# A change to a kernel

A Trainium2 kernel in raw Bass. Each change is traced through the code before it is run; then its result is given, and at the end why.

## The inputs

From the reference program:

~~~python
kernel_name = 'mk_xattn_ffn_d1_seqx_r4_2ed512'
~~~

The reference program's inputs, by name, type and shape:

~~~text
x: float32 [128, 128, 256]
ctx_1024: float32 [128, 128, 256]
L0_xattn_Wq: float32 [256, 256]
L0_xattn_Wk: float32 [256, 256]
L0_xattn_Wv: float32 [256, 256]
L0_xattn_Wo: float32 [256, 256]
L0_ffn_shared_up: float32 [2, 128, 256]
L0_ffn_shared_down: float32 [2, 256, 128]
L0_ffn_routed_up: float32 [16, 128, 256]
L0_ffn_routed_down: float32 [16, 256, 128]
L0_ffn_router_w: float32 [16, 256]
~~~

## The kernel

This version passes the check below.

~~~python
import concourse.bass as bass
from concourse import mybir
from contextlib import ExitStack
F32 = mybir.dt.float32
F32R = mybir.dt.float32r
BF16 = mybir.dt.bfloat16
F16 = mybir.dt.float16
ALU = mybir.AluOpType
ACT = mybir.ActivationFunctionType
AX = mybir.AxisListType
P = 128
B, S, E = 128, 128, 256
KC = E // P
NH, HD = 16, 16
GT = 4
G = B // GT
T = GT * P
NSH, NRT, TOPK, EH = 2, 16, 4, 128
NX = NSH + NRT
VP = HD + 1
VW = 3 * VP
NP3 = 3
HC = NH // KC
TERMS = [(0, 0), (0, 1), (0, 2), (1, 0), (1, 1), (2, 0)]
SROWS = len(TERMS) * HD
STACK_DMAS = len(TERMS) + NP3
SCALE = 1.0 / HD ** 0.5
EPS = 1e-5
ORDER = """
S0 U1 X0 ROUTE- d d LN1+ TA0 TB0 GT- u PV0 u XN+ OT0 u d OP0 d u
S1 u X1 d d TA1 u TB1 u PV1 d XT2_0 XT+ u d OT1 XD+ RT0 OP1 Q0+ Q1+
S2 u X2 d d TA2 u TB2 u CTX+ PV2 d XT2_1 u d OT2 RT1 OP2 K0+ K1+
S3 u X3 d d TA3 u TB3 u PV3 d XT2_2 u d OT3 RT2 V0+ OP3 V1+ d d XT2_3 FE RT3 FIN U0
""".split()
def steps():
    up, down, out = 2, 0, []
    for w in ORDER:
        if w == "u":
            out.append(("UP", up, -1))
            up += 1
        elif w == "d":
            out.append(("DN", down, -1))
            down += 1
        elif w in ("FE", "FIN"):
            out.append((w, 0, -1))
        elif w in ("U0", "U1"):
            out.append(("UP", int(w[1]), -int(w[1])))
        else:
            far = {"+": 1, "-": -1}.get(w[-1], 0)
            w = w.rstrip("+-")
            name, n = (w, 0) if w in ("CTX", "GT", "LN1", "XN", "XT", "XD", "ROUTE") else (w[:-1].rstrip("_"), int(w[-1]))
            out.append((name, n, far))
    assert up == NX and down == NX
    return out
STEP = steps()
FRONT = [e for e in STEP if e[2] == 1]
PROLOGUE = [(name, n, 0) for name, n, _ in FRONT]
FIRST = [e for e in STEP if e[2] != -1]
LAST = [e for e in STEP if e[2] != 1]
DRAIN = [e for e in STEP if e[2] == -1]
QBANK, VBANK = 0, 0
BANKS_OF = {"K": lambda n: [n], "V": lambda n: [VBANK + n], "XT": lambda n: [0, 1], "Q": lambda n: [QBANK + n],
            "S": lambda n: [0, 1, 2, 3], "TA": lambda n: [0, 1], "TB": lambda n: [2, 3], "PV": lambda n: [0, 1],
            "OT": lambda n: [2], "OP": lambda n: [3], "XT2": lambda n: [2], "RT": lambda n: [3],
            "GT": lambda n: [2], "FIN": lambda n: [0, 1]}
def uses(stages, b):
    return [(name, n) for name, n, _ in stages if name in BANKS_OF and b in BANKS_OF[name](n)]
class Uses:
    def __init__(self, stages, before):
        self.order = [uses(stages, b) for b in range(4)]
        self.before = before
    def nth(self, b, stage, n):
        return self.before[b] + self.order[b].index((stage, n)) + 1
def fills(*lists):
    return [sum(len(uses(x, b)) for x in lists) for b in range(4)]
def program(nc, x, ctx_t, wq, wk, wv, wo, sup, sdn, rup, rdn, rw, parts_dram, out):
    es = ExitStack()
    with es:
        def sb(name, shape, dt=F32):
            return es.enter_context(nc.sbuf_tensor(name, shape, dt))
        def sem(name):
            return es.enter_context(nc.semaphore(name))
        ident = sb("ident", [P, P])
        neg_half = sb("neg_half", [P, GT])
        sel = sb("sel", [P, NRT], F32R)
        self32 = sb("self32", [P, NRT])
        wp = [sb(f"wp{k}", [P, 4, KC, E], F32R) for k in "hl"]
        wu = [sb(f"wu{k}", [P, KC, NX, EH], F32R) for k in "hl"]
        wd = [sb(f"wd{k}", [P, NX, E], F32R) for k in "hl"]
        wr = sb("wr", [P, KC, NRT])
        xin = sb("xin", [P, GT, E])
        xy = [sb(f"xy{p}", [P, GT, E]) for p in range(2)]
        cg = sb("cg", [P, KC, T])
        at = [sb(f"at{k}", [P, KC, T], F32R) for k in "hl"]
        xn = sb("xn", [P, 2, E])
        qk = sb("qk", [P, KC, GT, NP3, P], BF16)
        stack = sb("stack", [P, 2, 2, NH, P], BF16)
        rest = sb("rest", [P, 2, T])
        vp = sb("vp", [P, GT, NH, VW], BF16)
        pr = sb("pr", [P, NH, P])
        ph = sb("ph", [P, NH, P], F16)
        pl = sb("pl", [P, NH, P], F16)
        od = sb("od", [P, NH, VP])
        o = sb("o", [P, NH, HD])
        ot = [sb(f"ot{k}", [P, KC, P], F32R) for k in "hl"]
        xn2 = sb("xn2", [P, E])
        t32 = sb("t32", [P, KC, P])
        x2 = [[sb(f"x2{k}{p}", [P, KC, T], F32R) for k in "hl"] for p in range(2)]
        gt = sb("gt", [P, T], F32R)
        act = sb("act", [P, 3, T])
        hh = sb("hh", [P, 3, T], F32R)
        hl = sb("hl", [P, 3, T], F32R)
        st1, mv1, ve1, rs1 = sb("st1", [P, GT, 6]), sb("mv1", [P, GT, 2]), sb("ve1", [P, GT]), sb("rs1", [P, GT])
        st2, mv2, ve2, rs2 = sb("st2", [P, 6]), sb("mv2", [P, 2]), sb("ve2", [P, 1]), sb("rs2", [P, 1])
        mx, nm, rd = sb("mx", [P, NH]), sb("nm", [P, NH]), sb("rd", [P, NH])
        lg, lm, nlm = sb("lg", [P, GT, NRT]), sb("lm", [P, GT, 8]), sb("nlm", [P, GT])
        rsum, rrec = sb("rsum", [P, GT]), sb("rrec", [P, GT])
        prob = sb("prob", [P, GT, NRT + TOPK])
        top = sb("top", [P, GT, 8])
        struck = sb("struck", [P, GT, NRT + TOPK])
        gate = sb("gate", [P, GT, NRT])
        pad = sb("pad", [P, 1])
        gs = sb("gs", [P, GT, 2 * NRT], F32R)
        A = [es.enter_context(nc.psum_tensor(f"A{b}", [P, 512], F32)) for b in range(4)]
        U = es.enter_context(nc.psum_tensor("U", [P, 512], F32))
        W = es.enter_context(nc.psum_tensor("W", [P, 512], F32))
        FB = [es.enter_context(nc.psum_tensor(f"F{c}", [P, 512], F32)) for c in range(KC)]
        w_in = [sem(f"w_in{k}") for k in range(2)]
        router_in = sem("router_in")
        w_hi = sem("w_hi")
        w_split = sem("w_split")
        const0 = sem("const0")
        const = sem("const")
        sel_set = sem("sel_set")
        dve_const = sem("dve_const")
        pool_set = sem("pool_set")
        x_in, x_res = sem("x_in"), sem("x_res")
        ctx_in = sem("ctx_in")
        stored = sem("stored")
        fillA = [sem(f"fillA{b}") for b in range(4)]
        drainA = [sem(f"drainA{b}") for b in range(4)]
        ctx_hi, ctx_lo = sem("ctx_hi"), sem("ctx_lo")
        hi_part = [sem(f"hi_part{k}") for k in range(2)]
        mid_part = [sem(f"mid_part{k}") for k in range(2)]
        parts = [sem(f"parts{k}") for k in range(2)]
        qk_out = sem("qk_out")
        stacked = [sem(f"stacked{k}") for k in range(2)]
        ln1_st, ln1_mv, ln1_ve, ln1_rs = sem("ln1_st"), sem("ln1_mv"), sem("ln1_ve"), sem("ln1_rs")
        xn_ready, xn_used = sem("xn_ready"), sem("xn_used")
        xt_hi = sem("xt_hi")
        mx_ready, nm_ready, p_hi = sem("mx_ready"), sem("nm_ready"), sem("p_hi")
        od_ready, rd_ready, o_ready, ot_hi = sem("od_ready"), sem("rd_ready"), sem("o_ready"), sem("ot_hi")
        ln2_st, ln2_mv, ln2_ve, ln2_rs = sem("ln2_st"), sem("ln2_mv"), sem("ln2_ve"), sem("ln2_rs")
        xn2_ready, x2_hi, x2_lo = sem("xn2_ready"), sem("x2_hi"), sem("x2_lo")
        rt_step, rt_exp = sem("rt_step"), sem("rt_exp")
        gate_set = sem("gate_set")
        gates = sem("gates")
        KR = 8
        upF, gelu, bcast, gated = sem("up_filled"), sem("gelu_done"), sem("bcast_filled"), sem("w_drained")
        h_hi, h_lo, dn_done = sem("h_hi"), sem("h_lo"), sem("dn_done")
        f_evict = sem("f_evict")
        block = es.enter_context(nc.Block())
        NP = 6
        stage = [pr[:, :, :].rearrange("p a b -> p (a b)"), stack[:, 0, :, :, :].rearrange("p s h t -> p (s h t)").bitcast(F32)]
        def weight_pieces():
            c = "(c p)"
            pieces = [[((k, k * KC * E), w.rearrange(f"{c} n -> p c n", p=P), lambda t, k=k: t[:, k, :, :], (KC, E))
                       for k, w in enumerate((wq, wk, wv, wo))]]
            pieces.append([((0, 0), sup.rearrange(f"{c} s e -> p c (s e)", p=P),
                            lambda t: t[:, :, 0:NSH, :].rearrange("p c s e -> p c (s e)"), (KC, NSH * EH)),
                           ((1, KC * NSH * EH), sdn, lambda t: t[:, 0:NSH, :], (NSH, E))])
            half = NRT // 2
            for k in range(2):
                pieces.append([((0, 0), rup.rearrange(f"{c} r e -> p c r e", p=P)[:, :, k * half:(k + 1) * half, :]
                                .rearrange("p c r e -> p c (r e)"),
                                lambda t, k=k: t[:, :, NSH + k * half:NSH + (k + 1) * half, :]
                                .rearrange("p c r e -> p c (r e)"), (KC, half * EH))])
            for k in range(2):
                pieces.append([((1, 0), rdn[:, k * half:(k + 1) * half, :],
                                lambda t, k=k: t[:, NSH + k * half:NSH + (k + 1) * half, :], (half, E))])
            return pieces
        PIECES = weight_pieces()
        TARGET = [lambda m: wp, lambda m: wd if m else wu, lambda m: wu, lambda m: wu, lambda m: wd, lambda m: wd]
        def staged(n, off, shape):
            a, b = shape
            return stage[n % 2][:, off:off + a * b].rearrange("p (a b) -> p a b", a=a)
        def tiles(ap):
            return ap.rearrange("p (i t) -> p i t", i=GT)
        def wait(eng, s, v):
            if isinstance(v, int) and v <= 0:
                return
            eng.wait_ge(s, v)
        def wait_apart(s, v):
            nc.vector.wait_ge(s, v)
            nc.vector.memset(pad[:, :], 0.0)
        def wait_filled(eng, u, b, stg, n):
            eng.wait_ge(fillA[b], u.nth(b, stg, n))
        def wait_drained(eng, u, b, stg, n):
            eng.wait_ge(drainA[b], u.nth(b, stg, n))
        def wait_free(eng, u, b, stg, n):
            wait(eng, drainA[b], u.nth(b, stg, n) - 1)
        lead, each = fills(PROLOGUE, FIRST), fills(STEP)
        def before(g):
            return [a + (g - 1) * k for a, k in zip(lead, each)]
        def run_steps(eng, stage_parts):
            def walk(stages, g, p, before):
                u = Uses(stages, before)
                for name, n, far in stages:
                    if name in stage_parts:
                        stage_parts[name](g + far, (p + far) % 2, n, u)
            walk(PROLOGUE, 0, 0, [0] * 4)
            walk(FIRST, 0, 0, fills(PROLOGUE))
            walk(STEP, 1, 1, before(1))
            with eng.Fori(0, (G - 4) // 2) as i:
                walk(STEP, i * 2 + 2, 0, before(i * 2 + 2))
                walk(STEP, i * 2 + 3, 1, before(i * 2 + 3))
            walk(STEP, G - 2, 0, before(G - 2))
            walk(LAST, G - 1, 1, before(G - 1))
            walk(DRAIN, G, 0, [a + k for a, k in zip(before(G - 1), fills(LAST))])
        @block.sync
        def _(sp):
            for n in range(NP):
                if n >= 2:
                    sp.wait_ge(w_split, n - 1)
                for (_, off), src, _, shape in PIECES[n]:
                    sp.dma_start(staged(n, off, shape), src).then_inc(w_in[n % 2], 16)
            sp.dma_start(wr[:, :, :], rw.rearrange("(c p) r -> p c r", p=P)).then_inc(router_in, 16)
            def load_x(row):
                sp.dma_start(xin[:, :, :], x[bass.ds(row, GT), :, :].rearrange("b s e -> s b e")).then_inc(x_in, 16)
            def keep_x(p):
                sp.dma_start(xy[p][:, :, :], xin[:, :, :]).then_inc(x_res, 16)
            def load_ctx(token):
                sp.dma_start(cg[:, :, :], ctx_t[:, bass.ds(token, T)].rearrange("(c p) t -> p c t", p=P)).then_inc(ctx_in, 16)
            def store(f, p, u):
                for k in range(2):
                    wait_drained(sp, u, k, "FIN", 0)
                    sp.dma_start(out[bass.ds(f * GT + 2 * k, 2), :, :].rearrange("b s e -> s b e"),
                                 xy[p][:, 2 * k:2 * k + 2, :]).then_inc(stored, 16)
            def next_ctx(g):
                sp.wait_ge(ctx_lo, g)
                load_ctx(g * T)
            def next_x(g, p, normalised=False, load=True):
                if not normalised:
                    sp.wait_ge(xn_ready, g * GT)
                keep_x(p)
                if load:
                    sp.wait_ge(x_res, g * 16)
                    load_x(g * GT)
            def keep_parts(g, p, what):
                for c in range(KC):
                    sp.wait_ge(parts[c], g * 3 + what + 1)
                    sp.dma_start(parts_dram[what][p][c, :, :, :, :, :].rearrange("i q d h t -> (d h) (i q) t"),
                                 qk[:, c, :, :, :].rearrange("p i q t -> p (i q) t")).then_inc(qk_out, 16)
            def load_stack(g, p, i):
                def rows(what, parts_, at_):
                    n = len(parts_) * HD
                    src = parts_dram[what][p][:, i, parts_[0]:parts_[-1] + 1, :, :, :]
                    sp.dma_start(stack[at_ * HD:at_ * HD + n, what, i % 2, :, :].rearrange("r (c h) t -> r c (h t)", c=KC),
                                 src.rearrange("c q d h t -> (q d) c (h t)")).then_inc(stacked[i % 2], 16)
                for k, (q, _) in enumerate(TERMS):
                    rows(0, [q], k)
                k = 0
                while k < len(TERMS):
                    n = 1
                    while k + n < len(TERMS) and TERMS[k + n][1] == TERMS[k][1] + n:
                        n += 1
                    rows(1, [t[1] for t in TERMS[k:k + n]], k)
                    k += n
            def front(g, p):
                keep_parts(g, p, 0)
                keep_parts(g, p, 1)
            def first_stacks(g, p, u=None):
                sp.wait_ge(qk_out, (g + 1) * 2 * KC * 16)
                for i in range(2):
                    if u is not None and STEP.index(("S", 2 + i, 0)) > STEP.index(("K", 0, 1)):
                        wait_filled(sp, u, 3, "S", 2 + i)
                    load_stack(g, p, i)
            def last_stacks(g, p, u):
                for i in range(2):
                    wait_filled(sp, u, 3, "S", i)
                    load_stack(g, p, 2 + i)
            def step(g, p, load=True):
                u = Uses(STEP, before(g))
                last_stacks(g, p, u)
                front(g + 1, 1 - p)
                first_stacks(g + 1, 1 - p, u)
                store(g - 1, 1 - p, u)
                sp.wait_ge(stored, g * 32)
                if load:
                    next_ctx(g + 2)
                next_x(g + 2, 1 - p, normalised=True, load=load)
            load_x(0)
            load_ctx(0)
            next_x(1, 0)
            front(0, 0)
            next_ctx(1)
            first_stacks(0, 0)
            u0 = Uses(FIRST, fills(PROLOGUE))
            last_stacks(0, 0, u0)
            next_x(2, 1)
            front(1, 1)
            next_ctx(2)
            first_stacks(1, 1, u0)
            step(1, 1)
            with sp.Fori(0, (G - 4) // 2) as i:
                step(i * 2 + 2, 0)
                step(i * 2 + 3, 1)
            step(G - 2, 0, load=False)
            u1 = Uses(LAST, before(G - 1))
            last_stacks(G - 1, 1, u1)
            store(G - 2, 0, u1)
            store(G - 1, 1, Uses(DRAIN, [a + k for a, k in zip(before(G - 1), fills(LAST))]))
            sp.wait_ge(stored, 32 * G)
        @block.tensor
        def _(pe):
            mm, tr = nc.tensor.matmul, nc.tensor.transpose
            def three(dst, wh, wl, mh, ml, first=True, last=True):
                passes = [(w(c), m(c)) for c in range(KC) for w, m in ((wh, mh), (wh, ml), (wl, mh))]
                for k, (w, m) in enumerate(passes):
                    ins = mm(dst, w, m, start=first and k == 0, stop=last and k == len(passes) - 1)
                return ins
            def proj(which, c_out):
                return [lambda c, k=k: wp[k][:, which, c, c_out * P:(c_out + 1) * P] for k in range(2)]
            def K(g, p, c, u):
                if c == 0:
                    pe.wait_ge(ctx_hi, g + 1)
                    pe.wait_ge(ctx_lo, g + 1)
                wait_free(pe, u, c, "K", c)
                three(A[c][:, :], *proj(1, c), lambda k: at[0][:, k, :], lambda k: at[1][:, k, :]).then_inc(fillA[c], 1)
            def V(g, p, n, u):
                b = VBANK + n
                wait_free(pe, u, b, "V", n)
                for k in range(2):
                    tok = slice((2 * n + k) * P, (2 * n + k + 1) * P)
                    ins = three(A[b][:, k * E:(k + 1) * E],
                                lambda c: at[0][:, c, tok], lambda c: at[1][:, c, tok],
                                lambda c: wp[0][:, 2, c, :], lambda c: wp[1][:, 2, c, :])
                ins.then_inc(fillA[b], 1)
            def XT(g, p, n, u):
                wait_free(pe, u, 0, "XT", 0)
                wait_free(pe, u, 1, "XT", 0)
                for i in range(GT):
                    pe.wait_ge(xn_ready, g * GT + i + 1)
                    for c in range(KC):
                        ins = tr(A[c][:, i * P:(i + 1) * P], xn[:, i % 2, c * P:(c + 1) * P], ident[:, :])
                        if i == GT - 1:
                            ins.then_inc(fillA[c], 1)
                        if c == KC - 1 and i < GT - 1:
                            ins.then_inc(xn_used, 1)
            def Q(g, p, c, u):
                if c == 0:
                    wait_drained(pe, u, 0, "XT", 0)
                    wait_drained(pe, u, 1, "XT", 0)
                b = QBANK + c
                wait_free(pe, u, b, "Q", c)
                three(A[b][:, :], *proj(0, c), lambda k: at[0][:, k, :], lambda k: at[1][:, k, :]).then_inc(fillA[b], 1)
            def Sc(g, p, i, u):
                pe.wait_ge(stacked[i % 2], (g * 2 + i // 2 + 1) * STACK_DMAS * 16)
                for b in range(4):
                    wait_free(pe, u, b, "S", i)
                    for k in range(4):
                        ins = mm(A[b][:, k * P:(k + 1) * P], stack[0:SROWS, 0, i % 2, 4 * b + k, :],
                                 stack[0:SROWS, 1, i % 2, 4 * b + k, :], start=True, stop=True)
                    ins.then_inc(fillA[b], 1)
            def transposes(u, stg, banks, i):
                for b in banks:
                    wait_free(pe, u, b, stg, i)
                    for k in range(4):
                        ins = tr(A[b][:, k * P:(k + 1) * P], pr[:, 4 * b + k, :], ident[:, :])
                    ins.then_inc(fillA[b], 1)
            def TA(g, p, i, u):
                transposes(u, "TA", (0, 1), i)
            def TB(g, p, i, u):
                transposes(u, "TB", (2, 3), i)
            def PV(g, p, i, u):
                pe.wait_ge(parts[i // 2], g * 3 + 3)
                for b in range(2):
                    wait_free(pe, u, b, "PV", i)
                    for k in range(NH // 2):
                        j = b * (NH // 2) + k
                        if k % 4 == 0:
                            wait_drained(pe, u, j // 4, "TA" if j < 8 else "TB", i)
                        dst = A[b][:, k * VW:(k + 1) * VW]
                        mm(dst, ph[:, j, :], vp[:, i, j, :], start=True, stop=False)
                        ins = mm(dst, pl[:, j, :], vp[:, i, j, :], start=False, stop=True)
                    ins.then_inc(fillA[b], 1)
            def OT(g, p, i, u):
                pe.wait_ge(o_ready, g * GT + i + 1)
                wait_free(pe, u, 2, "OT", i)
                of = o[:, :, :].rearrange("p h d -> p (h d)")
                for c in range(KC):
                    ins = tr(A[2][:, c * P:(c + 1) * P], of[:, c * P:(c + 1) * P], ident[:, :])
                ins.then_inc(fillA[2], 1)
            def OP(g, p, i, u):
                wait_drained(pe, u, 2, "OT", i)
                wait_free(pe, u, 3, "OP", i)
                three(A[3][:, 0:E], lambda c: ot[0][:, c, :], lambda c: ot[1][:, c, :],
                      lambda c: wp[0][:, 3, c, :], lambda c: wp[1][:, 3, c, :]).then_inc(fillA[3], 1)
            def XT2(g, p, i, u):
                pe.wait_ge(xn2_ready, g * GT + i + 1)
                wait_free(pe, u, 2, "XT2", i)
                for c in range(KC):
                    ins = tr(A[2][:, c * P:(c + 1) * P], xn2[:, c * P:(c + 1) * P], ident[:, :])
                ins.then_inc(fillA[2], 1)
            def RT(g, p, i, u):
                wait_drained(pe, u, 2, "XT2", i)
                wait_free(pe, u, 3, "RT", i)
                for c in range(KC):
                    ins = mm(A[3][:, 0:NRT], t32[:, c, :], wr[:, c, :], start=c == 0, stop=c == KC - 1)
                ins.then_inc(fillA[3], 1)
            def GTr(g, p, n, u):
                pe.wait_ge(gates, g + 1)
                wait_free(pe, u, 2, "GT", 0)
                for i in range(GT):
                    ins = tr(A[2][0:2 * NRT, i * P:(i + 1) * P], gs[:, i, :].bitcast(F32), ident[:, :])
                ins.then_inc(fillA[2], 1)
            def UP(f, p, r, u):
                if r == 0:
                    pe.wait_ge(x2_lo, (f + 1) * GT)
                wait(pe, gelu, f * NX + r)
                three(U[:, :], lambda c: wu[0][:, c, r, :], lambda c: wu[1][:, c, r, :],
                      lambda c: x2[p][0][:, c, :], lambda c: x2[p][1][:, c, :]).then_inc(upF, 1)
                if r >= NSH:
                    if r == NSH:
                        wait_drained(pe, u, 2, "GT", 0)
                    wait(pe, gated, f * NRT + r - NSH)
                    e = r - NSH
                    mm(W[:, :], sel[:, e:e + 1].broadcast_to([P, P]), gt[:, :], start=True, stop=True).then_inc(bcast, 1)
            def DN(f, p, r, u):
                pe.wait_ge(h_lo, f * NX + r + 1)
                if r == 0:
                    wait(pe, f_evict, f * 2)
                for c in range(KC):
                    for k, (w, h) in enumerate(((wd[0], hh), (wd[0], hl), (wd[1], hh))):
                        ins = mm(FB[c][:, :], w[:, r, c * P:(c + 1) * P], h[:, r % 3, :],
                                 start=r == 0 and k == 0, stop=r == NX - 1 and k == 2)
                ins.then_inc(dn_done, 1)
            def FIN(f, p, n, u):
                pe.wait_ge(f_evict, f * 2 + 2)
                for b in range(2):
                    wait_free(pe, u, b, "FIN", 0)
                    for k in range(2):
                        for c in range(KC):
                            i = 2 * b + k
                            ins = tr(A[b][:, k * E + c * P:k * E + (c + 1) * P], cg[:, c, i * P:(i + 1) * P], ident[:, :])
                    ins.then_inc(fillA[b], 1)
            pe.wait_ge(const, 1)
            pe.wait_ge(dve_const, 1)
            pe.wait_ge(w_split, NP)
            pe.wait_ge(router_in, 16)
            run_steps(pe, {"K": K, "V": V, "XT": XT, "Q": Q, "S": Sc, "TA": TA, "TB": TB, "PV": PV, "OT": OT,
                           "OP": OP, "XT2": XT2, "RT": RT, "GT": GTr, "UP": UP, "DN": DN, "FIN": FIN})
        @block.scalar
        def _(act_e):
            ac = nc.scalar.activation
            def split_high(g, c, what, u, b, stg):
                wait_filled(act_e, u, b, stg, c)
                wait(act_e, qk_out, (g * 2 + what) * KC * 16)
                ac(qk[:, c, :, 0, :], tiles(A[b][:, :]), ACT.Copy).then_inc(hi_part[c], 1)
            def K(g, p, c, u):
                split_high(g, c, 1, u, c, "K")
            def V(g, p, n, u):
                b = VBANK + n
                wait_filled(act_e, u, b, "V", n)
                for k in range(2):
                    ins = ac(vp[:, 2 * n + k, :, 0:HD],
                             A[b][:, k * E:(k + 1) * E].rearrange("p (h d) -> p h d", h=NH), ACT.Copy)
                ins.then_inc(hi_part[n], 1)
            def XD(g, p, n, u):
                for c in range(KC):
                    wait_filled(act_e, u, c, "XT", 0)
                    ac(at[0][:, c, :], A[c][:, :], ACT.Copy).then_inc(xt_hi, 1)
            def Q(g, p, c, u):
                split_high(g, c, 0, u, QBANK + c, "Q")
            def X(g, p, i, u):
                for b in range(4):
                    act_e.wait_ge(nm_ready, g * 16 + 4 * i + b + 1)
                    for k in range(4):
                        j = 4 * b + k
                        ins = ac(pr[:, j, :], A[b][:, k * P:(k + 1) * P], ACT.Exp, bias=nm[:, j:j + 1], scale=SCALE)
                    ins.then_inc(drainA[b], 1)
            def high_parts(g, u, stg, banks, i):
                for b in banks:
                    wait_filled(act_e, u, b, stg, i)
                    ac(ph[:, 4 * b:4 * b + 4, :].rearrange("p h t -> p (h t)"), A[b][:, :], ACT.Copy).then_inc(p_hi, 1)
            def TA(g, p, i, u):
                high_parts(g, u, "TA", (0, 1), i)
            def TB(g, p, i, u):
                high_parts(g, u, "TB", (2, 3), i)
            def OT(g, p, i, u):
                wait_filled(act_e, u, 2, "OT", i)
                ac(ot[0][:, :, :].rearrange("p c t -> p (c t)"), A[2][:, 0:E], ACT.Copy).then_inc(ot_hi, 1)
            def XT2(g, p, i, u):
                wait_filled(act_e, u, 2, "XT2", i)
                wait(act_e, x2_lo, g * GT + i)
                ac(t32[:, :, :].rearrange("p c t -> p (c t)"), A[2][:, 0:E], ACT.Copy).then_inc(drainA[2], 1)
            def ROUTE(g, p, n, u):
                act_e.wait_ge(rt_step, g * KR + 2)
                for i in range(GT):
                    ins = ac(gate[:, i, :], lg[:, i, :], ACT.Exp, bias=nlm[:, i:i + 1])
                ins.then_inc(rt_exp, 1)
            def GTr(g, p, n, u):
                wait_filled(act_e, u, 2, "GT", 0)
                ac(gt[0:2 * NRT, :], A[2][0:2 * NRT, :], ACT.Copy).then_inc(drainA[2], 1)
            def UP(f, p, r, u):
                act_e.wait_ge(upF, f * NX + r + 1)
                wait(act_e, h_lo, f * NX + r - 2)
                ac(act[:, r % 3, :], U[:, :], ACT.Gelu).then_inc(gelu, 1)
            def FE(f, p, n, u):
                act_e.wait_ge(dn_done, (f + 1) * NX)
                for c in range(KC):
                    ac(cg[:, c, :], FB[c][:, :], ACT.Copy).then_inc(f_evict, 1)
            act_e.wait_ge(w_split, NP)
            act_e.wait_ge(dve_const, 1)
            run_steps(act_e, {"K": K, "V": V, "XD": XD, "Q": Q, "X": X, "TA": TA, "TB": TB, "OT": OT, "XT2": XT2,
                              "ROUTE": ROUTE, "GT": GTr, "UP": UP, "FE": FE})
        @block.vector
        def _(dve):
            v = nc.vector
            v.memset(vp[:, :, :, :].rearrange("p t h v -> p (t h v)"), 0.0).then_inc(const0, 1)
            v.memset(gt[:, :].bitcast(F32), 0.0)
            v.memset(neg_half[:, :], -0.5)
            dve.wait_ge(const0, 1)
            for k in range(TOPK):
                v.memset(prob[:, :, NRT + k:NRT + k + 1], -1.0 - k)
            v.memset(vp[:, :, :, HD:HD + 1], 1.0)
            dve.wait_ge(sel_set, 2)
            v.tensor_copy(sel[:, :], self32[:, :]).then_inc(dve_const, 1)
            count = [0, 0]
            hi = 0
            for n in range(NP):
                count[n % 2] += 16 * len(PIECES[n])
                dve.wait_ge(w_in[n % 2], count[n % 2])
                jobs = [(staged(n, off, shape), [part(t) for t in TARGET[n](m)])
                        for (m, off), _, part, shape in PIECES[n]]
                for src, (h, _) in jobs:
                    v.tensor_copy(h, src).then_inc(w_hi, 1)
                hi += len(jobs)
                dve.wait_ge(w_hi, hi)
                for src, (h, l) in jobs:
                    ins = v.tensor_tensor(l, src, h.bitcast(F32), ALU.subtract)
                ins.then_inc(w_split, 1)
            def CTX(g, p, n, u):
                dve.wait_ge(ctx_in, (g + 1) * 16)
                wait_filled(dve, u, QBANK + 1, "Q", 1)
                v.tensor_copy(at[0][:, :, :], cg[:, :, :]).then_inc(ctx_hi, 1)
            def split_rest(g, c, what, u, b, stg):
                wait(dve, parts[c], g * 3 + what)
                dve.wait_ge(hi_part[c], g * 3 + what + 1)
                v.tensor_tensor(tiles(rest[:, c, :]), tiles(A[b][:, :]), qk[:, c, :, 0, :], ALU.subtract).then_inc(drainA[b], 1)
                wait_drained(dve, u, b, stg, c)
                v.tensor_copy(qk[:, c, :, 1, :], tiles(rest[:, c, :])).then_inc(mid_part[c], 1)
            def Q(g, p, c, u):
                split_rest(g, c, 0, u, QBANK + c, "Q")
            def K(g, p, c, u):
                split_rest(g, c, 1, u, c, "K")
            def V(g, p, n, u):
                b = VBANK + n
                dve.wait_ge(parts[n], g * 3 + 2)
                dve.wait_ge(hi_part[n], g * 3 + 3)
                for k in range(2):
                    ins = v.tensor_tensor(rest[:, n, k * E:(k + 1) * E].rearrange("p (h d) -> p h d", h=NH),
                                          A[b][:, k * E:(k + 1) * E].rearrange("p (h d) -> p h d", h=NH),
                                          vp[:, 2 * n + k, :, 0:HD], ALU.subtract)
                ins.then_inc(drainA[b], 1)
                wait_drained(dve, u, b, "V", n)
                for k in range(2):
                    ins = v.tensor_copy(vp[:, 2 * n + k, :, VP:VP + HD],
                                        rest[:, n, k * E:(k + 1) * E].rearrange("p (h d) -> p h d", h=NH))
                ins.then_inc(mid_part[n], 1)
            def LN1(g, p, n, u):
                dve.wait_ge(x_in, (g + 1) * 16)
                for i in range(GT):
                    ins = v.bn_stats(st1[:, i, :], xin[:, i, :])
                ins.then_inc(ln1_st, 1)
                wait_apart(ln1_st, g + 1)
                for i in range(GT):
                    ins = v.bn_aggr(mv1[:, i, :], st1[:, i, :])
                ins.then_inc(ln1_mv, 1)
                dve.wait_ge(ln1_mv, g + 1)
                v.tensor_scalar(ve1[:, :], mv1[:, :, 1], EPS, None, ALU.add).then_inc(ln1_ve, 1)
            def normalise(g, tiles):
                for i in tiles:
                    if i < 2:
                        wait(dve, xn_used, g * (GT - 1))
                    else:
                        dve.wait_ge(xn_used, g * (GT - 1) + i - 1)
                    v.tensor_scalar(xn[:, i % 2, :], xin[:, i, :], mv1[:, i, 0:1], rs1[:, i:i + 1],
                                    ALU.subtract, ALU.mult).then_inc(xn_ready, 1)
            def XN(g, p, n, u):
                dve.wait_ge(ln1_rs, g + 1)
                normalise(g, (0, 1))
            def XT(g, p, n, u):
                normalise(g, (2, 3))
            def XD(g, p, n, u):
                for c in range(KC):
                    dve.wait_ge(xt_hi, g * KC + c + 1)
                    v.tensor_tensor(at[1][:, c, :], A[c][:, :], at[0][:, c, :].bitcast(F32), ALU.subtract)\
                        .then_inc(drainA[c], 1)
            def Sc(g, p, i, u):
                for b in range(4):
                    wait_filled(dve, u, b, "S", i)
                    v.reduce_max(mx[:, 4 * b:4 * b + 4], A[b][:, :].rearrange("p (h t) -> p h t", h=4), AX.X)\
                        .then_inc(mx_ready, 1)
                    dve.wait_ge(mx_ready, g * 16 + 4 * i + b + 1)
                    v.tensor_scalar(nm[:, 4 * b:4 * b + 4], mx[:, 4 * b:4 * b + 4], -SCALE, None, ALU.mult)\
                        .then_inc(nm_ready, 1)
            def low_parts(g, banks, i):
                for b in banks:
                    dve.wait_ge(p_hi, g * 16 + 4 * i + b + 1)
                    hs = slice(4 * b, 4 * b + 4)
                    v.tensor_tensor(pl[:, hs, :].rearrange("p h t -> p (h t)"), A[b][:, :],
                                    ph[:, hs, :].rearrange("p h t -> p (h t)"), ALU.subtract).then_inc(drainA[b], 1)
            def TA(g, p, i, u):
                low_parts(g, (0, 1), i)
            def TB(g, p, i, u):
                low_parts(g, (2, 3), i)
            def PV(g, p, i, u):
                for b in range(2):
                    wait_filled(dve, u, b, "PV", i)
                    hs = slice(b * NH // 2, (b + 1) * NH // 2)
                    v.tensor_reduce(od[:, hs, :],
                                    A[b][:, 0:NH // 2 * VW].rearrange("p (h q e) -> p h e q", h=NH // 2, q=3),
                                    AX.X, ALU.add).then_inc(drainA[b], 1)
                for b in range(2):
                    wait_drained(dve, u, b, "PV", i)
                v.reciprocal(rd[:, :], od[:, :, HD]).then_inc(rd_ready, 1)
                dve.wait_ge(rd_ready, g * GT + i + 1)
                v.tensor_tensor(o[:, :, :], od[:, :, 0:HD], rd[:, :].unsqueeze(2).broadcast_to([P, NH, HD]), ALU.mult)\
                    .then_inc(o_ready, 1)
            def OT(g, p, i, u):
                dve.wait_ge(ot_hi, g * GT + i + 1)
                v.tensor_tensor(ot[1][:, :, :].rearrange("p c t -> p (c t)"), A[2][:, 0:E],
                                ot[0][:, :, :].rearrange("p c t -> p (c t)").bitcast(F32), ALU.subtract)\
                    .then_inc(drainA[2], 1)
            def OP(g, p, i, u):
                if i == 0:
                    dve.wait_ge(x_res, (g + 1) * 16)
                wait_filled(dve, u, 3, "OP", i)
                v.tensor_tensor(xy[p][:, i, :], A[3][:, 0:E], xy[p][:, i, :], ALU.add).then_inc(drainA[3], 1)
                wait_drained(dve, u, 3, "OP", i)
                v.bn_stats(st2[:, :], xy[p][:, i, :]).then_inc(ln2_st, 1)
                wait_apart(ln2_st, g * GT + i + 1)
                v.bn_aggr(mv2[:, :], st2[:, :]).then_inc(ln2_mv, 1)
                dve.wait_ge(ln2_mv, g * GT + i + 1)
                v.tensor_scalar(ve2[:, :], mv2[:, 1:2], EPS, None, ALU.add).then_inc(ln2_ve, 1)
                dve.wait_ge(ln2_rs, g * GT + i + 1)
                v.tensor_scalar(xn2[:, :], xy[p][:, i, :], mv2[:, 0:1], rs2[:, 0:1], ALU.subtract, ALU.mult)\
                    .then_inc(xn2_ready, 1)
            def XT2(g, p, i, u):
                wait_drained(dve, u, 2, "XT2", i)
                dst = slice(i * P, (i + 1) * P)
                v.tensor_copy(x2[p][0][:, :, dst], t32[:, :, :]).then_inc(x2_hi, 1)
                dve.wait_ge(x2_hi, g * GT + i + 1)
                v.tensor_tensor(x2[p][1][:, :, dst], t32[:, :, :], x2[p][0][:, :, dst].bitcast(F32), ALU.subtract)\
                    .then_inc(x2_lo, 1)
            def RT(g, p, i, u):
                wait_filled(dve, u, 3, "RT", i)
                v.tensor_copy(lg[:, i, :], A[3][:, 0:NRT]).then_inc(drainA[3], 1)
            def ROUTE(g, p, n, u):
                done = [g * KR]
                def link(ins):
                    done[0] = done[0] + 1
                    ins.then_inc(rt_step, 1)
                    wait_apart(rt_step, done[0])
                wait_apart(drainA[3], u.before[3])
                for i in range(GT):
                    ins = v.max(lm[:, i, :], lg[:, i, :])
                link(ins)
                link(v.tensor_scalar(nlm[:, :], lm[:, :, 0], -1.0, None, ALU.mult))
                dve.wait_ge(rt_exp, g + 1)
                link(v.reduce_sum(rsum[:, :], gate[:, :, :], AX.X))
                link(v.reciprocal(rrec[:, :], rsum[:, :]))
                link(v.tensor_tensor(prob[:, :, 0:NRT], gate[:, :, :],
                                     rrec[:, :].unsqueeze(2).broadcast_to([P, GT, NRT]), ALU.mult))
                for i in range(GT):
                    ins = v.max(top[:, i, :], prob[:, i, 0:NRT])
                link(ins)
                link(v.tensor_copy(top[:, :, TOPK:8], prob[:, :, NRT:NRT + TOPK]))
                for i in range(GT):
                    ins = v.match_replace(struck[:, i, :], top[:, i, :], prob[:, i, :], 0.0)
                link(ins)
                v.tensor_tensor(gate[:, :, :], prob[:, :, 0:NRT], struck[:, :, 0:NRT], ALU.subtract).then_inc(gate_set, 1)
                dve.wait_ge(gate_set, g * 2 + 1)
                v.tensor_copy(gs[:, :, 0:NRT], gate[:, :, :]).then_inc(gate_set, 1)
                dve.wait_ge(gate_set, g * 2 + 2)
                v.tensor_tensor(gs[:, :, NRT:2 * NRT], gate[:, :, :], gs[:, :, 0:NRT].bitcast(F32), ALU.subtract)\
                    .then_inc(gates, 1)
            def UP(f, p, r, u):
                s = r % 3
                dve.wait_ge(gelu, f * NX + r + 1)
                if r >= NSH:
                    dve.wait_ge(bcast, f * NRT + r - NSH + 1)
                    v.tensor_tensor(act[:, s, :], W[:, :], act[:, s, :], ALU.mult).then_inc(gated, 1)
                    dve.wait_ge(gated, f * NRT + r - NSH + 1)
                wait(dve, dn_done, f * NX + r - 2)
                v.tensor_copy(hh[:, s, :], act[:, s, :]).then_inc(h_hi, 1)
            def FIN(f, p, n, u):
                for b in range(2):
                    wait_filled(dve, u, b, "FIN", 0)
                    v.tensor_tensor(xy[p][:, 2 * b:2 * b + 2, :].rearrange("p i e -> p (i e)"), A[b][:, :],
                                    xy[p][:, 2 * b:2 * b + 2, :].rearrange("p i e -> p (i e)"), ALU.add)\
                        .then_inc(drainA[b], 1)
            run_steps(dve, {"CTX": CTX, "Q": Q, "K": K, "V": V, "LN1": LN1, "XN": XN, "XT": XT, "XD": XD, "S": Sc, "TA": TA, "TB": TB, "PV": PV, "OT": OT,
                            "OP": OP, "XT2": XT2, "RT": RT, "ROUTE": ROUTE, "UP": UP, "FIN": FIN})
        @block.gpsimd
        def _(pool):
            q = nc.gpsimd
            q.memset(ident[:, :], 0.0)
            q.memset(self32[:, :], 0.0).then_inc(pool_set, 1)
            pool.wait_ge(pool_set, 1)
            q.affine_select(out=ident[:, :], in_=ident[:, :], compare_op=ALU.not_equal, fill=1.0,
                            base=0, pattern=[[-1, P]], channel_multiplier=1).then_inc(const, 1)
            for k in range(2):
                q.affine_select(out=self32[:, :], in_=self32[:, :], compare_op=ALU.not_equal, fill=1.0,
                                base=-k * NRT, pattern=[[-1, NRT]], channel_multiplier=1).then_inc(sel_set, 1)
                pool.wait_ge(sel_set, k + 1)
            pool.wait_ge(dve_const, 1)
            def CTX(g, p, n, u):
                pool.wait_ge(ctx_hi, g + 1)
                q.tensor_tensor(at[1][:, :, :], cg[:, :, :], at[0][:, :, :].bitcast(F32), ALU.subtract).then_inc(ctx_lo, 1)
            def split_low(g, c, what):
                pool.wait_ge(mid_part[c], g * 3 + what + 1)
                q.tensor_tensor(qk[:, c, :, 2, :], tiles(rest[:, c, :]), qk[:, c, :, 1, :], ALU.subtract).then_inc(parts[c], 1)
            def Q(g, p, c, u):
                split_low(g, c, 0)
            def K(g, p, c, u):
                split_low(g, c, 1)
            def V(g, p, n, u):
                pool.wait_ge(mid_part[n], g * 3 + 3)
                for k in range(2):
                    ins = q.tensor_tensor(vp[:, 2 * n + k, :, 2 * VP:2 * VP + HD],
                                          rest[:, n, k * E:(k + 1) * E].rearrange("p (h d) -> p h d", h=NH),
                                          vp[:, 2 * n + k, :, VP:VP + HD], ALU.subtract)
                ins.then_inc(parts[n], 1)
            def LN1(g, p, n, u):
                pool.wait_ge(ln1_ve, g + 1)
                q.tensor_tensor(rs1[:, :], ve1[:, :], neg_half[:, :], ALU.pow).then_inc(ln1_rs, 1)
            def OP(g, p, i, u):
                pool.wait_ge(ln2_ve, g * GT + i + 1)
                q.tensor_tensor(rs2[:, :], ve2[:, :], neg_half[:, 0:1], ALU.pow).then_inc(ln2_rs, 1)
            def UP(f, p, r, u):
                s = r % 3
                pool.wait_ge(h_hi, f * NX + r + 1)
                q.tensor_tensor(hl[:, s, :], act[:, s, :], hh[:, s, :].bitcast(F32), ALU.subtract).then_inc(h_lo, 1)
            run_steps(pool, {"CTX": CTX, "Q": Q, "K": K, "V": V, "LN1": LN1, "OP": OP, "UP": UP})
def transposed_weights(inputs):
    import numpy as np
    def c(a):
        return np.ascontiguousarray(a)
    def heads(w):
        w = np.asarray(w).reshape(KC, HC, HD, E).transpose(0, 2, 1, 3)
        return c(w.reshape(E, E).T)
    return {
        "wq": heads(inputs["L0_xattn_Wq"]),
        "wk": heads(inputs["L0_xattn_Wk"]),
        "wv": c(np.asarray(inputs["L0_xattn_Wv"]).T),
        "wo": c(np.asarray(inputs["L0_xattn_Wo"]).T),
        "sup": c(np.asarray(inputs["L0_ffn_shared_up"]).transpose(2, 0, 1)),
        "sdn": c(np.asarray(inputs["L0_ffn_shared_down"]).transpose(2, 0, 1)),
        "rup": c(np.asarray(inputs["L0_ffn_routed_up"]).transpose(2, 0, 1)),
        "rdn": c(np.asarray(inputs["L0_ffn_routed_down"]).transpose(2, 0, 1)),
        "rw": c(np.asarray(inputs["L0_ffn_router_w"]).T),
    }
def kernel(**inputs):
    import numpy as np
    import concourse.bacc as bacc
    from concourse.bass_utils import run_bass_kernel_spmd
    nc = bacc.Bacc("TRN2", target_bir_lowering=False, num_devices=1)
    arrays = {"x": np.ascontiguousarray(inputs["x"]),
              "ctx_t": np.ascontiguousarray(np.asarray(inputs["ctx_1024"]).reshape(B * S, E).T)}
    arrays.update(transposed_weights(inputs))
    args = [nc.dram_tensor(f"in_{k}", a.shape, mybir.dt.from_np(a.dtype), kind="ExternalInput").ap()
            for k, a in arrays.items()]
    out = nc.dram_tensor("out", (B, S, E), F32, kind="ExternalOutput").ap()
    parts_dram = [[nc.dram_tensor(f"parts_{what}{p}", (KC, GT, NP3, HD, HC, P), BF16, kind="Internal").ap()
                   for p in range(2)] for what in "qk"]
    program(nc, *args, parts_dram, out)
    r = run_bass_kernel_spmd(nc, [{f"in_{k}": a for k, a in arrays.items()}], core_ids=[0])
    return r.results[0]["out"]
~~~

## The check

Each version is built for the chip and then run in the instruction-level simulator with its race detector on. The run must end, and the outputs must be finite and agree with the reference within bounds. A version can fail by a data race, a semaphore race, a deadlock, NaN or inf, wrong values, a read of memory that it has not written, or a refusal by the build. The simulator fills memory that was never written with NaN and refuses most reads of bytes that still belong to an earlier tile.

## Change 1, to the kernel above

~~~diff
--- before.py
+++ after.py
@@ -27,10 +27,10 @@
 SCALE = 1.0 / HD ** 0.5
 EPS = 1e-5
 ORDER = """
-S0 U1 X0 ROUTE- d d LN1+ TA0 TB0 GT- u PV0 u XN+ OT0 u d OP0 d u
-S1 u X1 d d TA1 u TB1 u PV1 d XT2_0 XT+ u d OT1 XD+ RT0 OP1 Q0+ Q1+
-S2 u X2 d d TA2 u TB2 u CTX+ PV2 d XT2_1 u d OT2 RT1 OP2 K0+ K1+
-S3 u X3 d d TA3 u TB3 u PV3 d XT2_2 u d OT3 RT2 V0+ OP3 V1+ d d XT2_3 FE RT3 FIN U0
+S0 ROUTE- X0 d d TA0 TB0 LN1+ GT- u PV0 u XN+ OT0 u d OP0 d u
+S1 N0 u X1 d d TA1 u TB1 d u PV1 XT0+ XT2_0 d XT1+ OT1 XD+ u Q0+ RT0 Q1+ OP1
+S2 N1 u X2 d d TA2 u TB2 d u PV2 CTX+ XT2_1 d OT2 u K0+ RT1 K1+ OP2
+S3 N2 u X3 d d TA3 u TB3 d u PV3 XT2_2 d OT3 u RT2 OP3 V0+ N3 d d XT2_3 FE RT3 R1 U0 V1+ FIN U1
 """.split()
 def steps():
     up, down, out = 2, 0, []
@@ -44,11 +44,11 @@
         elif w in ("FE", "FIN"):
             out.append((w, 0, -1))
         elif w in ("U0", "U1"):
-            out.append(("UP", int(w[1]), -int(w[1])))
+            out.append(("UP", int(w[1]), 0))
         else:
             far = {"+": 1, "-": -1}.get(w[-1], 0)
             w = w.rstrip("+-")
-            name, n = (w, 0) if w in ("CTX", "GT", "LN1", "XN", "XT", "XD", "ROUTE") else (w[:-1].rstrip("_"), int(w[-1]))
+            name, n = (w, 0) if w in ("CTX", "GT", "LN1", "XN", "XD", "ROUTE") else (w[:-1].rstrip("_"), int(w[-1]))
             out.append((name, n, far))
     assert up == NX and down == NX
     return out
@@ -59,7 +59,7 @@
 LAST = [e for e in STEP if e[2] != 1]
 DRAIN = [e for e in STEP if e[2] == -1]
 QBANK, VBANK = 0, 0
-BANKS_OF = {"K": lambda n: [n], "V": lambda n: [VBANK + n], "XT": lambda n: [0, 1], "Q": lambda n: [QBANK + n],
+BANKS_OF = {"K": lambda n: [n], "V": lambda n: [VBANK + n], "XT": lambda n: [0, 1] if n else [], "Q": lambda n: [QBANK + n],
             "S": lambda n: [0, 1, 2, 3], "TA": lambda n: [0, 1], "TB": lambda n: [2, 3], "PV": lambda n: [0, 1],
             "OT": lambda n: [2], "OP": lambda n: [3], "XT2": lambda n: [2], "RT": lambda n: [3],
             "GT": lambda n: [2], "FIN": lambda n: [0, 1]}
@@ -337,9 +337,10 @@
                                 lambda c: wp[0][:, 2, c, :], lambda c: wp[1][:, 2, c, :])
                 ins.then_inc(fillA[b], 1)
             def XT(g, p, n, u):
-                wait_free(pe, u, 0, "XT", 0)
-                wait_free(pe, u, 1, "XT", 0)
-                for i in range(GT):
+                if n == 0:
+                    for c in range(KC):
+                        wait_free(pe, u, c, "XT", 1)
+                for i in (2 * n, 2 * n + 1):
                     pe.wait_ge(xn_ready, g * GT + i + 1)
                     for c in range(KC):
                         ins = tr(A[c][:, i * P:(i + 1) * P], xn[:, i % 2, c * P:(c + 1) * P], ident[:, :])
@@ -349,8 +350,8 @@
                             ins.then_inc(xn_used, 1)
             def Q(g, p, c, u):
                 if c == 0:
-                    wait_drained(pe, u, 0, "XT", 0)
-                    wait_drained(pe, u, 1, "XT", 0)
+                    wait_drained(pe, u, 0, "XT", 1)
+                    wait_drained(pe, u, 1, "XT", 1)
                 b = QBANK + c
                 wait_free(pe, u, b, "Q", c)
                 three(A[b][:, :], *proj(0, c), lambda k: at[0][:, k, :], lambda k: at[1][:, k, :]).then_inc(fillA[b], 1)
@@ -468,7 +469,7 @@
                 ins.then_inc(hi_part[n], 1)
             def XD(g, p, n, u):
                 for c in range(KC):
-                    wait_filled(act_e, u, c, "XT", 0)
+                    wait_filled(act_e, u, c, "XT", 1)
                     ac(at[0][:, c, :], A[c][:, :], ACT.Copy).then_inc(xt_hi, 1)
             def Q(g, p, c, u):
                 split_high(g, c, 0, u, QBANK + c, "Q")
@@ -591,7 +592,8 @@
                 dve.wait_ge(ln1_rs, g + 1)
                 normalise(g, (0, 1))
             def XT(g, p, n, u):
-                normalise(g, (2, 3))
+                if n == 1:
+                    normalise(g, (2, 3))
             def XD(g, p, n, u):
                 for c in range(KC):
                     dve.wait_ge(xt_hi, g * KC + c + 1)
@@ -644,6 +646,7 @@
                 v.bn_aggr(mv2[:, :], st2[:, :]).then_inc(ln2_mv, 1)
                 dve.wait_ge(ln2_mv, g * GT + i + 1)
                 v.tensor_scalar(ve2[:, :], mv2[:, 1:2], EPS, None, ALU.add).then_inc(ln2_ve, 1)
+            def N(g, p, i, u):
                 dve.wait_ge(ln2_rs, g * GT + i + 1)
                 v.tensor_scalar(xn2[:, :], xy[p][:, i, :], mv2[:, 0:1], rs2[:, 0:1], ALU.subtract, ALU.mult)\
                     .then_inc(xn2_ready, 1)
@@ -657,29 +660,28 @@
             def RT(g, p, i, u):
                 wait_filled(dve, u, 3, "RT", i)
                 v.tensor_copy(lg[:, i, :], A[3][:, 0:NRT]).then_inc(drainA[3], 1)
-            def ROUTE(g, p, n, u):
-                done = [g * KR]
-                def link(ins):
-                    done[0] = done[0] + 1
-                    ins.then_inc(rt_step, 1)
-                    wait_apart(rt_step, done[0])
-                wait_apart(drainA[3], u.before[3])
+            def link(ins, count):
+                ins.then_inc(rt_step, 1)
+                wait_apart(rt_step, count)
+            def R(g, p, n, u):
+                wait_apart(drainA[3], u.nth(3, "RT", GT - 1))
                 for i in range(GT):
                     ins = v.max(lm[:, i, :], lg[:, i, :])
-                link(ins)
-                link(v.tensor_scalar(nlm[:, :], lm[:, :, 0], -1.0, None, ALU.mult))
+                link(ins, g * KR + 1)
+                v.tensor_scalar(nlm[:, :], lm[:, :, 0], -1.0, None, ALU.mult).then_inc(rt_step, 1)
+            def ROUTE(g, p, n, u):
                 dve.wait_ge(rt_exp, g + 1)
-                link(v.reduce_sum(rsum[:, :], gate[:, :, :], AX.X))
-                link(v.reciprocal(rrec[:, :], rsum[:, :]))
+                link(v.reduce_sum(rsum[:, :], gate[:, :, :], AX.X), g * KR + 3)
+                link(v.reciprocal(rrec[:, :], rsum[:, :]), g * KR + 4)
                 link(v.tensor_tensor(prob[:, :, 0:NRT], gate[:, :, :],
-                                     rrec[:, :].unsqueeze(2).broadcast_to([P, GT, NRT]), ALU.mult))
+                                     rrec[:, :].unsqueeze(2).broadcast_to([P, GT, NRT]), ALU.mult), g * KR + 5)
                 for i in range(GT):
                     ins = v.max(top[:, i, :], prob[:, i, 0:NRT])
-                link(ins)
-                link(v.tensor_copy(top[:, :, TOPK:8], prob[:, :, NRT:NRT + TOPK]))
+                link(ins, g * KR + 6)
+                link(v.tensor_copy(top[:, :, TOPK:8], prob[:, :, NRT:NRT + TOPK]), g * KR + 7)
                 for i in range(GT):
                     ins = v.match_replace(struck[:, i, :], top[:, i, :], prob[:, i, :], 0.0)
-                link(ins)
+                link(ins, g * KR + 8)
                 v.tensor_tensor(gate[:, :, :], prob[:, :, 0:NRT], struck[:, :, 0:NRT], ALU.subtract).then_inc(gate_set, 1)
                 dve.wait_ge(gate_set, g * 2 + 1)
                 v.tensor_copy(gs[:, :, 0:NRT], gate[:, :, :]).then_inc(gate_set, 1)
@@ -702,7 +704,7 @@
                                     xy[p][:, 2 * b:2 * b + 2, :].rearrange("p i e -> p (i e)"), ALU.add)\
                         .then_inc(drainA[b], 1)
             run_steps(dve, {"CTX": CTX, "Q": Q, "K": K, "V": V, "LN1": LN1, "XN": XN, "XT": XT, "XD": XD, "S": Sc, "TA": TA, "TB": TB, "PV": PV, "OT": OT,
-                            "OP": OP, "XT2": XT2, "RT": RT, "ROUTE": ROUTE, "UP": UP, "FIN": FIN})
+                            "OP": OP, "N": N, "XT2": XT2, "RT": RT, "R": R, "ROUTE": ROUTE, "UP": UP, "FIN": FIN})
         @block.gpsimd
         def _(pool):
             q = nc.gpsimd
~~~

### Trace

1. The diff in order.
 - ORDER: new sequence with stages N0..N3, XT0/XT1 and R1; ROUTE, LN1, CTX, V1, U0 and U1 move.
 - `steps()`: U0 and U1 both get far 0; XT leaves the unnumbered list.
 - BANKS_OF: XT counts banks 0,1 only for n=1.
 - PE XT/Q: XT is split in halves; A[0], A[1], `xn`, `xn_ready`, `xn_used`, fillA.
 - ACT XD: index XT,1.
 - DVE XT: normalise only at n=1.
 - DVE OP/N: the `xn2` write moves to N.
 - DVE ROUTE/R: `lm`, `nlm` move to R in the same step; `rt_step` counts become explicit.
 - The DVE stage table gains N and R.

2. Parser and counts. The `u` entries are 4+4+4+4=16, so `up` goes 2 to 18=NX. The `d` entries are 4+4+4+6=18. "XT0+" gives ("XT",0,1), "XT2_0" gives ("XT2",0,0), "N0" ("N",0,0), "R1" ("R",1,0). The assert holds, and names absent from an engine's table are skipped.

3. Does the new UP/DN interleave hang? Sequence: UP0,1 at the step's end; then DN0,1, UP2,3,4, DN2,3, UP5, UP6, DN4,5, UP7, DN6, UP8, DN7, UP9, UP10, DN8,9, UP11, DN10, UP12, DN11, UP13, UP14, DN12,13, UP15, DN14, UP16, DN15, UP17, DN16,17. DVE UP waits `dn_done, f*NX + r - 2`, that is DN r-3: UP4 needs DN1, UP5 DN2, UP6 DN3, UP14 DN11, UP17 DN14, all earlier. DN r needs `h_lo` of UP r, also earlier. Every engine walks one list, so waits on earlier entries cannot cycle.

4. U0 and U1 for group g now precede `FIN` and the next step. U0 waits `x2_lo, (f+1)*GT`, met by XT2_3 before it. PE waits `gelu, f*NX`: all 18 of group g-1, whose UP17 is earlier. For r=0 and 1, DVE needs `dn_done` g*18-2 and g*18-1; DN17 of g-1 precedes FE. DN0 of g comes in the next step and waits `f_evict, f*2`, so FB is not overwritten before FE. FIRST contains both U entries, DRAIN neither, so every count occurs once per group.

5. Can UP2 use stale gates? ROUTE-, GT- and then the first `u` keep order, and PE UP2 waits `wait_drained(pe, u, 2, "GT", 0)`. ACT rewrites `gt` only after the GT fill, which PE issues after the last W matmul; the Trainium skill's PSUM page says MATMULs start and complete in program order.

6. XT split. `wait_free(pe, u, c, "XT", 1)` at XT0 covers everything before XT1 in bank c. Between XT0 and XT1 stand only XT2_0 (bank 2) and DN (FB), so PV1 is the last use, drained by DVE. In the prologue the value is 0 and the wait is skipped. For g=0: XN makes `xn_ready` 2 (slots 0,1); PE XT0 transposes i=0,1 and raises `xn_used` to 2; DVE XT1 waits 1 and 2, writes slots 0,1 again, `xn_ready` 4; PE XT1 reads them, `xn_used` 3, and fillA rises once per bank at i=3. A middle group g=5: bases 15 and 20, same steps. Does the next XN overwrite slot 1 while i=3 is read? DVE XD waits `xt_hi`, which ACT raises after that fill. Closed.

7. Is there any index left for ("XT",0) in a bank list? PE, Q and XD all use 1 now; no stale lookup is printed.

8. N: `mv2`, `rs2` and `xn2` are single buffers. The order is OP0 N0 OP1 N1 OP2 N2 OP3 N3. Pool writes `rs2` for i+1 after `ln2_ve` i+2, raised by DVE behind N i. `xn2` for N1 needs the transposes of XT2_0 finished; DVE XT2_0 waited `wait_drained(dve, u, 2, "XT2", i)`, which follows the PE fill, and stands before N1. The same holds for N3 after XT2_2, and for next-group N0 after XT2_3. `mv2` was waited on with `ln2_mv`, `rs2` is waited on with `ln2_rs` in N.

9. XT2/RT with `t32`: RT0 is now behind Q0, but before XT2_1. ACT XT2_1 waits a fill behind RT0 on PE and `x2_lo` for DVE's read. Likewise RT1/XT2_2, RT2/XT2_3, RT3/next XT2_0. Bank 2 in row 1 runs S1, TB1, XT2_0, OT1; bank 3 runs S1, TB1, RT0, OP1; all counts derive from the same list.

10. R and ROUTE. R waits drainA[3] at RT3, a bank-3 count equal to the old `u.before[3]`. `rt_step` for g=0: max gives 1, waited apart; `nlm` gives 2, unwaited on DVE. Is a same-engine hazard open, since the Trainium skill's VectorE page says DRAIN does not make a read-after-write safe? Only ACT reads `nlm`, after `rt_step, g*KR + 2`. Then 3..8 in ROUTE; the next group begins at 9. ROUTE's first DVE link follows `rt_exp`, which follows count 2, so no wait can be met early. For the last group R is in LAST and ROUTE in DRAIN with g=31: R gives 249 and 250, ROUTE 251 to 256.

11. Overwrites around that gap: `lg` is rewritten by RT0 after DVE's `rt_exp` wait; `nlm` and `lm` by the next R, later still. `gate` is written by ACT once `rt_step` reaches the R counts, behind DVE's last gate reads. DVE is strict FIFO. ACT's ROUTE before X0 waits only on R of the previous step.

12. CTX moved behind PV2: it follows Q1, and DVE waits Q1's fill before writing `at[0]`; Pool waits `ctx_hi`. K waits both. FE overwrites `cg`; ACT passed K, whose fill implies `ctx_lo`, so Pool has read it. In `step`, SP reloads `cg` only after `stored`, hence after FIN.

13. V1 between U0 and FIN: ACT V1 writes `vp[:, 2..3]` after a PE fill behind PV3. Bank 1 order is K1, V1, FIN; FIN's `wait_free` awaits V1's drain. Next PV2 waits `parts[1]`. `at` is rewritten by XD in the following step, after PE has passed V1. DVE V1 waits `parts[1]` at g*3+2, K's low part.

14. SP: S2 precedes K0, S3 follows it, so `first_stacks` waits S3 only; slot 0 is safe because `qk_out` for K follows K on PE, behind S2. `last_stacks` waits S0 and S1, before Q0. ACT K waits both Q stores; Q0 and Q1 are earlier. No cycle. `next_x` reloads `xin` after FIN's drain, behind LN1+, XN+ and XT1+.

15. LN1 behind TB0 still precedes XN, and Pool's `rs1` is awaited through `ln1_rs`. No new operand type, memory or size appears.

16. Weighing: no fault found. The riskiest new access is PE XT0's early write into A[0] and A[1] without a counted use of its own; `wait_free(pe, u, c, "XT", 1)` and the absence of bank 0/1 stages before XT1 close it. The forecast is a pass, with residual risk in a cross-engine overlap missed in the long reorder.

Verdict before the run: it passes the check (chance of passing: 89 in 100).

### Result

The version passed the check.

## Why change 1 passed

A near version failed with a data race:

~~~text
RaceCondition: Single-core race (core 0)
READ(lg) without proper synchronization with prior op WRITE(lg) which is DVE instruction #195, but this READ is only synchronized with DVE instructions through #193.
Prior Instruction I-7555 : DVE TensorCopy wait:S[fillA3]>=16 out=[dt.float32@lg_set+48:[[64, 128], [1, 16]]] in=[dt.float32@A3_set:[[512, 128], [1, 16]]]  update:S[drainA3]++1
Current Instruction I-7561 : DVE Max out=[dt.float32@lm_set+24:[[32, 128], [1, 8]]] in=[dt.float32@lg_set+48:[[64, 128], [1, 16]]]  update:S[rt_step]++1
~~~

From that version to this one:

~~~diff
--- before.py
+++ after.py
@@ -665,5 +665,5 @@
                 wait_apart(rt_step, count)
             def R(g, p, n, u):
-                wait_apart(drainA[3], u.before[3])
+                wait_apart(drainA[3], u.nth(3, "RT", GT - 1))
                 for i in range(GT):
                     ins = v.max(lm[:, i, :], lg[:, i, :])
~~~

The easiest place to break was the move of the routing head from `ROUTE-`, run one step later, to `R1` in the same step, right after `RT3`. `wait_apart(drainA[3], u.nth(3, "RT", GT - 1))` keeps it right. Bank 3 has 16 uses per step (S, TB, OP and RT, four each), with RT3 the last, so the wait is `before` + 16.

The near version kept `u.before[3]`, which counts uses before the step began. In the old `ROUTE` that total already included the previous group's RT3. In `R` it is 16 too low, and for group 0 it is 0, since the prologue has no bank-3 use.

The message fits group 0: the copy waits `S[fillA3]>=16` and writes `lg_set+48`, which is `lg[:, 3, :]`. The Max into `lm_set+24`, i=3, reads it while synchronised only through #193, short of the write at #195.

The deciding rule comes from the message: the checker wants a wait reaching the producer, or an explicit drain behind it, even between two instructions of the Vector engine. The Trainium skill's VectorE page agrees that DRAIN does not protect a same-engine read after write, but says one intervening DVE op removes the stale read. Here a `memset` and three `max` intervene, so harm on a chip is unlikely (not run).

The trace in hindsight. The forecast was right. Step 10 decided it: it found the new count equal to the old `u.before[3]` one step later, which recounts to `before` + 16, though it did not ask what `u.before[3]` would mean inside `R`. Step 16 ranked XT0 as riskiest and left this wait out.

Step 3 is false in "Every engine walks one list": `block.sync` never calls `run_steps` and has its own order, handled in step 14. Step 13 is false in "Bank 1 order is K1, V1, FIN": S3, TA3 and PV3 lie between K1 and V1. Step 4 is false in "U0 and U1 for group g now precede `FIN`": the row ends `U0 V1+ FIN U1`, so only U0 precedes FIN and U1 follows it. None of these changes the outcome. No step rested on left-out lines. The pass settles, for the simulator, the doubt about a missed overlap in step 16.

To carry over. When a stage moves across a step boundary in a software-pipelined kernel, recompute each wait built from a step-start count such as `u.before[3]`, and check that it still reaches the producer, even on the same Vector engine.
